# A change to a kernel

A Trainium2 kernel in raw Bass. Each change is traced through the code before it is run; then its result is given, and at the end why.

## The inputs

From the reference program:

~~~python
kernel_name = 'mk_sandwich_d1_jaxref_r4_d1c13b'
_drawn_inputs = setup_inputs
def setup_inputs(seed: int=0):
    np.random.seed(seed)
    _w = jnp.asarray
    def _L0_attn_setup():
        import jax, jax.numpy as jnp
        import numpy as np
        EMBED_DIM = 512
        NUM_HEADS = 16
        HEAD_DIM = EMBED_DIM // NUM_HEADS
        WINDOW = 128
        THETA = 10000.0
        def _rope_cos_sin(seq_len, dim, dtype):
            inv_freq = 1.0 / THETA ** (jnp.arange(0, dim, 2, dtype=jnp.float32) / dim)
            t = jnp.arange(seq_len, dtype=jnp.float32)
            angles = t[:, None] * inv_freq[None, :]
            angles = jnp.repeat(angles, 2, axis=-1)
            return (jnp.cos(angles).astype(dtype), jnp.sin(angles).astype(dtype))
        def _rotate_half(x):
            x2 = x.reshape(*x.shape[:-1], x.shape[-1] // 2, 2)
            rot = jnp.stack([-x2[..., 1], x2[..., 0]], axis=-1)
            return rot.reshape(x.shape)
        key = jax.random.key(seed)
        k1, k2, k3, k4 = jax.random.split(key, 4)
        x = jax.random.normal(k1, (2, 512, EMBED_DIM), dtype=jnp.float32)
        scale = 1.0 / np.sqrt(EMBED_DIM)
        W_qkv = jax.random.normal(k2, (EMBED_DIM, 3 * EMBED_DIM), dtype=jnp.float32) * scale
        W_out = jax.random.normal(k3, (EMBED_DIM, EMBED_DIM), dtype=jnp.float32) * scale
        b_out = jax.random.normal(k4, (EMBED_DIM,), dtype=jnp.float32) * 0.01
        return {'x': x, 'W_qkv': W_qkv, 'W_out': W_out, 'b_out': b_out}
    _L0_attn_in = _L0_attn_setup()
    def _L0_ffn_setup():
        import jax, jax.numpy as jnp
        import numpy as np
        D_MODEL = 512
        D_EXPERT = 2048
        EPS = 1e-08
        def ternary_quant(w):
            scale = jnp.mean(jnp.abs(w)) + EPS
            q = jnp.clip(jnp.round(w / scale), -1.0, 1.0) * scale
            return w + jax.lax.stop_gradient(q - w)
        key = jax.random.key(seed)
        k_x, k_up, k_gate, k_down = jax.random.split(key, 4)
        std_in = 1.0 / np.sqrt(D_MODEL)
        std_exp = 1.0 / np.sqrt(D_EXPERT)
        return {'x': jax.random.normal(k_x, (4, 512, D_MODEL), dtype=jnp.float32), 'W_up': jax.random.normal(k_up, (D_EXPERT, D_MODEL), dtype=jnp.float32) * std_in, 'W_gate': jax.random.normal(k_gate, (D_EXPERT, D_MODEL), dtype=jnp.float32) * std_in, 'W_down': jax.random.normal(k_down, (D_MODEL, D_EXPERT), dtype=jnp.float32) * std_exp}
    _L0_ffn_in = _L0_ffn_setup()
    _d = {'L0_attn_x': _L0_attn_in['x'], 'L0_attn_W_qkv': _L0_attn_in['W_qkv'], 'L0_attn_W_out': _L0_attn_in['W_out'], 'L0_attn_b_out': _L0_attn_in['b_out'], 'L0_ffn_W_up': _L0_ffn_in['W_up'], 'L0_ffn_W_gate': _L0_ffn_in['W_gate'], 'L0_ffn_W_down': _L0_ffn_in['W_down']}
    _x0 = _d['L0_attn_x']
    _d['L0_attn_x'] = jax.random.normal(jax.random.fold_in(jax.random.key(seed), 1), (2, 2048, 512), dtype=_x0.dtype)
    del _x0
    return _d
def setup_inputs(seed=0):
    import zlib
    import numpy as np
    out = dict(_drawn_inputs(seed))
    spreads = {}
    factors = {}
    for name, (base, spread) in spreads.items():
        noise = np.random.default_rng([zlib.crc32(name.encode()), seed]).standard_normal(out[name].shape)
        drawn = base * np.exp(spread * noise) if base else spread * noise
        out[name] = jnp.asarray(drawn.astype(out[name].dtype))
    for name, factor in factors.items():
        out[name] = (out[name] * factor).astype(out[name].dtype)
    return out
~~~

## The kernel

This version passes the check below. Parts that the changes do not touch are left out, as marked.

~~~python
from contextlib import ExitStack
import numpy as np
import concourse.bass as bass
from concourse import mybir
P = 128
F32 = mybir.dt.float32
F16 = mybir.dt.float16
I32 = mybir.dt.int32
ALU = mybir.AluOpType
ACT = mybir.ActivationFunctionType
AX = mybir.AxisListType
D = 512
H = 16
HD = D // H
# ... lines 15 to 17 left out
TOK = BATCH * SEQ
MT = 512
NM = TOK // MT
TT = MT // P
DC = D // P
NG = H // 4
STEPS = TT * 2
UNITS = NG * STEPS
PER_BATCH = SEQ // MT
EPS = 1e-5
QKV_SCALE = 32.0
P_SCALE = 2.0 ** 14
XN_SCALE = 2.0 ** 10
# ... lines 31 to 77 stand in the diff
        for step in self.steps:
            for kind, idx, _ in step:
                if (kind, idx) not in self.jobs:
                    self.jobs.append((kind, idx))
        for job in self.jobs:
            self.ends[max(s for s, step in enumerate(self.steps) for p in step if p[:2] == job)].append(job)
FIRST, MIDDLE, LAST = Plan(False, True), Plan(True, True), Plan(True, False)
assert len(MIDDLE.jobs) % 2 == 0 and FIRST.jobs[-2:] == MIDDLE.jobs[-2:]
def jobs_before(plan, i):
    if plan is FIRST:
        return len(BEFORE)
    return len(BEFORE) + len(FIRST.jobs) - len(MIDDLE.jobs) + i * len(MIDDLE.jobs)
# ... lines 90 to 101 stand in the diff
    engine.wait_ge(semaphore, value)
def worked_out(engine, *values):
    return [v if isinstance(v, int) else engine.snap(engine.to_reg(v)) for v in values]
def settled(engine, semaphore):
    engine.wait_ge(semaphore, 1)
def layer(nc, x, w_qkv, w_out, b_out, w_up, w_gate, w_down, cos_t, sin_t, bands, ident_in, out):
    with ExitStack() as whole:
        X = whole.enter_context(nc.sbuf_tensor("X", [P, NM * TT, D], F32))
        ident = whole.enter_context(nc.sbuf_tensor("ident", [P, P], F32))
        minus_half = whole.enter_context(nc.sbuf_tensor("minus_half", [P, TT], F32))
        attention(nc, X, ident, minus_half, x, w_qkv, w_out, b_out, cos_t, sin_t, bands, ident_in)
        ffn(nc, X, ident, minus_half, w_up, w_gate, w_down, out)
def attention(nc, X, ident, minus_half, x, w_qkv, w_out, b_out, cos_t, sin_t, bands, ident_in):
    with ExitStack() as ctx:
        def sb(name, shape, dt=F32):
            return ctx.enter_context(nc.sbuf_tensor(name, shape, dt))
        def ps(name):
            return ctx.enter_context(nc.psum_tensor(name, [P, 512], F32))
        def sem(name):
            return ctx.enter_context(nc.semaphore(name))
        W = sb("W", [P, 3, DC, D])
        Wo = sb("Wo", [P, DC, D])
# ... lines 124 to 129 left out
        xnT = sb("xnT", [P, DC, MT])
# ... lines 131 to 134 left out
        st_y = sb("st_y", [P, TT, 6])
        mv_y = sb("mv_y", [P, TT, 2])
        var_y = sb("var_y", [P, TT])
        rstd_y = sb("rstd_y", [P, TT])
        rot = sb("rot", [P, 2, MT])
        swp = sb("swp", [P, 2, MT])
        split = sb("split", [P, 2, 2, MT], F16)
# ... lines 142 to 145 left out
        Vp = sb("Vp", [P, 2, TT, 4, 2 * HD], F16)
        Vc = sb("Vc", [P, H, 2 * HD], F16)
        prob = sb("prob", [P, 4, 2, 2 * P])
        peak = sb("peak", [P, 4, 2])
        rsum = sb("rsum", [P, 2, 4])
        rinv = sb("rinv", [P, 2, 4])
# ... lines 152 to 158 stand in the diff
        wmax, wmax_all, p2, p2_inv, p2_sq = (sb(n, [P, 1]) for n in ("wmax", "wmax_all", "p2", "p2_inv", "p2_sq"))
        p2_bits = sb("p2_bits", [P, 1], I32)
        w_scale, neg_score_scale, o_scale = (sb(n, [P, 1]) for n in ("w_scale", "neg_score_scale", "o_scale"))
        spill = nc.dram_tensor("spill", [2, 2, P, MT], F16).ap()
        S_ps = [ps("S0"), ps("S1")]
        PT_ps = [ps("PT0"), ps("PT1")]
        O_ps = [ps("O0"), ps("O1")]
        J_ps = [ps("J0"), ps("J1")]
        x0_in, x1_in, x_rest_in, w_in, wo_in = sem("x0_in"), sem("x1_in"), sem("x_rest_in"), sem("w_in"), sem("wo_in")
        const_in, bias_in, table_in, band0_in = sem("const_in"), sem("bias_in"), sem("table_in"), sem("band0_in")
        q_spilled, k_spilled, q_packed, k_packed = sem("q_spilled"), sem("k_spilled"), sem("q_packed"), sem("k_packed")
# ... lines 170 to 174 left out
        job_full = sem("job_full")
        cos_done, swap_done, vT_done, v_hi_done, v_lo_done = (
            sem("cos_done"), sem("swap_done"), sem("vT_done"), sem("v_hi_done"), sem("v_lo_done"))
        xnT_done, oT_done, y_copied = sem("xnT_done"), sem("oT_done"), sem("y_copied")
        sin_done, rot_done, r_hi_done, r_lo_done = sem("sin_done"), sem("rot_done"), sem("r_hi_done"), sem("r_lo_done")
        k_carried, v_carried = sem("k_carried"), sem("v_carried")
        x_stats, x_mv, x_var, x_rstd, xn_done = sem("x_stats"), sem("x_mv"), sem("x_var"), sem("x_rstd"), sem("xn_done")
        y_stats, y_mv, y_var, y_rstd = sem("y_stats"), sem("y_mv"), sem("y_var"), sem("y_rstd")
        z_done, x1_done = sem("z_done"), sem("x1_done")
        def emptied(engine, job, i):
            kind, idx = job
            i = tile_of(job, i)
            if kind in ("Q", "K"):
                at_least(engine, swap_done, 2 * (i * NG + idx) + (1 if kind == "Q" else 2))
            elif kind == "V":
                at_least(engine, vT_done, i * NG + idx + 1)
            elif kind == "VT":
                at_least(engine, v_lo_done, i * NG + idx + 1)
            elif kind == "OT":
                at_least(engine, oT_done, i * NG + idx + 1)
            elif kind == "T":
                at_least(engine, xnT_done, i * DC + idx + 1)
            elif kind == "Y":
                at_least(engine, y_copied, i * TT + idx + 1)
        block = ctx.enter_context(nc.Block())
        @block.sync
        def _(sp):
            x_tiles = x.rearrange("b (n p) d -> p (b n) d", p=P)
            sp.dma_start(X[:, 0:TT, :], x_tiles[:, 0:TT, :]).then_inc(x0_in, 16)
            sp.dma_start(W[:], w_qkv.rearrange("s (c p) n -> p s c n", p=P)).then_inc(w_in, 16)
            sp.dma_start(ident[:], ident_in).then_inc(const_in, 16)
            sp.dma_start(band[:], bands[1]).then_inc(const_in, 16)
            sp.dma_start(cosT[:], cos_t[0]).then_inc(table_in, 16)
            sp.dma_start(sinT[:], sin_t[0]).then_inc(table_in, 16)
            sp.dma_start(band0[:], bands[0]).then_inc(band0_in, 16)
            sp.dma_start(X[:, TT:2 * TT, :], x_tiles[:, TT:2 * TT, :]).then_inc(x1_in, 16)
            sp.dma_start(Wo[:], w_out.rearrange("(c p) n -> p c n", p=P)).then_inc(wo_in, 16)
            sp.dma_start(bias_bc[:], b_out.rearrange("(a n) -> a n", a=1).to_broadcast([P, D])).then_inc(bias_in, 16)
            sp.dma_start(X[:, 2 * TT:, :], x_tiles[:, 2 * TT:, :]).then_inc(x_rest_in, 16)
            def pack(i, g):
# ... lines 215 to 238 stand in the diff
                used = worked_out(sp, i * UNITS + (NG - 1) * STEPS + 2)[0]
                sp.wait_ge(cos_done, rotations)
# ... lines 241 to 252 stand in the diff
            macro_tile(NM - 1, LAST)
        @block.gpsimd
        def _(pool):
            pool.memset(minus_half[:], -0.5).then_inc(set_up, 1)
            pool.memset(Kc[:], 0.0).then_inc(set_up, 1)
            pool.memset(Vc[:], 0.0).then_inc(set_up, 1)
            pool.wait_ge(set_up, 3)
            def rstd_of_x(i):
                moments = worked_out(pool, TT * (i + 1))[0]
                settled(pool, set_up)
                pool.wait_ge(x_mv, moments)
# ... lines 264 to 276 stand in the diff
                    pool.wait_ge(swap_done, n + a + 1)
                    pool.tensor_tensor(swp[:, a, :], swp[:, a, :], sinT[:], ALU.mult).then_inc(sin_done, 1)
                def add(a):
                    pool.wait_ge(cos_done, n + a + 1)
                    pool.wait_ge(sin_done, n + a + 1)
                    pool.tensor_tensor(rot[:, a, :], rot[:, a, :], swp[:, a, :], ALU.add).then_inc(rot_done, 1)
                def low(a):
                    pool.wait_ge(r_hi_done, n + a + 1)
                    pool.tensor_tensor(split[:, a, 1], rot[:, a, :], split[:, a, 0], ALU.subtract).then_inc(r_lo_done, 1)
                times_sin(0)
                add(0)
                times_sin(1)
# ... lines 289 to 321 stand in the diff
                kind, g = job
                n = tile_of(job, i) * NG + g
                if kind == "V":
                    act.wait_ge(job_full, number + 1)
                    nc.scalar.activation(vT[:], J_ps[bank][:], ACT.Copy).then_inc(vT_done, 1)
                elif kind == "VT":
                    act.wait_ge(job_full, number + 1)
                    at_least(act, av_done, (n - 1) * STEPS)
                    at_least(act, v_carried, n - 1)
                    nc.scalar.activation(Vp[:, g % 2, :, :, 0:HD],
                                         J_ps[bank][:].rearrange("p (t h d) -> p t h d", t=TT, h=4),
                                         ACT.Copy).then_inc(v_hi_done, 1)
                elif kind == "OT":
                    act.wait_ge(job_full, number + 1)
                    nc.scalar.activation(oT[:, g, :], J_ps[bank][:], ACT.Copy).then_inc(oT_done, 1)
                elif kind == "T":
                    act.wait_ge(job_full, number + 1)
                    nc.scalar.activation(xnT[:, g, :], J_ps[bank][:], ACT.Copy).then_inc(xnT_done, 1)
            def rotated_high(job, i):
                kind, g = job
                a = "QK".index(kind)
                n = tile_of(job, i) * NG + g
                act.wait_ge(rot_done, 2 * n + a + 1)
                at_least(act, (q_spilled, k_spilled)[a], 16 * n)
                nc.scalar.activation(split[:, a, 0], rot[:, a, :], ACT.Copy).then_inc(r_hi_done, 1)
            def exp(i, u):
                act.wait_ge(logit_done, i * UNITS + u + 1)
                if u % 2 == 0:
                    at_least(act, o_inv, i * (UNITS // 2) + u // 2 - 1)
# ... lines 351 to 356 left out
            def p_high(i, u):
                act.wait_ge(pt_done, i * UNITS + u + 1)
                at_least(act, av_done, i * UNITS + u - 1)
                nc.scalar.activation(p_hi[:, u % 2, :, :],
                                     PT_ps[u % 2][:].rearrange("p (a k) -> p a k", a=4),
                                     ACT.Copy, scale=P_SCALE).then_inc(p_hi_done, 1)
            def macro_tile(i, plan):
                for u in range(UNITS):
                    if u + 1 < UNITS or plan is not LAST:
                        exp(i, u + 1)
# ... lines 367 to 380 stand in the diff
                macro_tile(i, MIDDLE)
            macro_tile(NM - 1, LAST)
            done = jobs_before(LAST, NM - 1) + len(LAST.jobs)
            empty(AFTER[0], NM, done, done % 2)
        @block.vector
        def _(dve):
            def layer_norm_stats(i, t):
                x_row = X[:, bass.ds(i * TT + t, 1), :]
                nc.vector.bn_stats(st_x[:, t, :], x_row).then_inc(x_stats, 1)
            def layer_norm_moments(i):
                counts = worked_out(dve, *(i * TT + t + 1 for t in range(TT)))
                for t in range(TT):
                    settled(dve, x0_in)
                    dve.wait_ge(x_stats, counts[t])
                    nc.vector.bn_aggr(mv_x[:, t, :], st_x[:, t, :]).then_inc(x_mv, 1)
            def layer_norm(i, t):
                dve.wait_ge(x_rstd, i + 1)
                x_row = X[:, bass.ds(i * TT + t, 1), :]
                nc.vector.tensor_scalar(xn[:, t:t + 1, :], x_row, mv_x[:, t, 0:1], rstd_x[:, t:t + 1],
                                        ALU.subtract, ALU.mult).then_inc(xn_done, 1)
            def empty(job, i, number, bank):
                kind, g = job
                tile = tile_of(job, i)
                n = tile * NG + g
                if kind in ("Q", "K"):
                    a = 0 if kind == "Q" else 1
                    dve.wait_ge(job_full, number + 1)
                    dve.wait_ge(table_in, 32 * (tile + 1))
                    at_least(dve, r_lo_done, 2 * n + a - 1)
                    nc.vector.tensor_tensor(rot[:, a, :], J_ps[bank][:], cosT[:], ALU.mult).then_inc(cos_done, 1)
                    nc.vector.stream_shuffle(swp[:, a, :], J_ps[bank][:],
                                             [d ^ 1 for d in range(HD)]).then_inc(swap_done, 1)
                elif kind == "VT":
                    dve.wait_ge(v_hi_done, n + 1)
                    nc.vector.tensor_tensor(Vp[:, g % 2, :, :, HD:2 * HD],
                                            J_ps[bank][:].rearrange("p (t h d) -> p t h d", t=TT, h=4),
                                            Vp[:, g % 2, :, :, 0:HD], ALU.subtract).then_inc(v_lo_done, 1)
                elif kind == "Y":
                    dve.wait_ge(job_full, number + 1)
                    nc.vector.tensor_tensor(y_sb[:, g, :], J_ps[bank][:], bias_bc[:], ALU.add).then_inc(y_copied, 1)
            def logits(i, u):
                first_tile = u // 2 % TT == 0
                scored, transposed, bands_in = worked_out(
                    dve, i * UNITS + u + 1, i * UNITS + u - 3, 16 * (i + 1 + u // UNITS))
                settled(dve, x0_in)
                dve.wait_ge(score_done, scored)
                at_least(dve, pt_done, transposed)
                if first_tile and u % 2 == 0:
                    dve.wait_ge(band0_in, bands_in)
                for h in range(2):
                    e = nc.vector.tensor_tensor_reduce(
                        out=prob[:, u % 4, h, :], in0=S_ps[u % 2][:, h * 2 * P:(h + 1) * 2 * P],
                        in1=(band0 if first_tile else band)[:], scale=neg_score_scale[:], scalar=3.0e38,
                        op0=ALU.add, op1=ALU.min, accum_out=peak[:, u % 4, h:h + 1])
                e.then_inc(logit_done, 1)
            def p_low(i, u):
                dve.wait_ge(p_hi_done, i * UNITS + u + 1)
                at_least(dve, av_done, i * UNITS + u - 1)
# ... lines 439 to 445 stand in the diff
                nc.vector.tensor_reduce(
                    o_raw[:, k % 2, :, :],
                    O_ps[k % 2][:, 0:4 * 2 * HD].rearrange("p (h s d) -> p h d s", h=4, s=2),
                    AX.X, ALU.add).then_inc(o_read, 1)
# ... lines 450 to 458 stand in the diff
                nc.vector.tensor_copy(Kc[:, 4 * g:4 * g + 4, :], Kp[:, g % 2, :, MT - P:MT]).then_inc(k_carried, 1)
            def carry_v(i, g):
                dve.wait_ge(av_done, (i * NG + g) * STEPS + 2)
                nc.vector.tensor_copy(Vc[:, 4 * g:4 * g + 4, :], Vp[:, g % 2, TT - 1, :, :]).then_inc(v_carried, 1)
# ... lines 463 to 486 stand in the diff
                    if u + 2 < UNITS or plan is not LAST:
                        logits(i, u + 2)
                    for job in plan.ends[u]:
                        n = plan.jobs.index(job)
# ... lines 491 to 522 stand in the diff
            layer_norm_moments(0)
            for t in range(TT):
                layer_norm(0, t)
            dve.wait_ge(w_in, 16)
            nc.vector.tensor_reduce(wmax[:], W[:].rearrange("p s c n -> p (s c n)"), AX.X, ALU.max,
                                    apply_absolute_value=True).then_inc(wmax_done, 1)
            dve.wait_ge(wmax_spread, 1)
# ... lines 530 to 536 left out
            nc.vector.tensor_scalar(o_scale[:], p2[:], 1.0 / (QKV_SCALE * P_SCALE), None, ALU.mult).then_inc(scales, 1)
            dve.wait_ge(scales, 4)
            nc.vector.tensor_scalar(w_scale[:], p2_inv[:], QKV_SCALE, None, ALU.mult).then_inc(scales, 1)
            nc.vector.tensor_scalar(neg_score_scale[:], p2_sq[:], -float(np.float32(HD ** -0.5)) / QKV_SCALE ** 2,
# ... lines 541 to 547 left out
            for n, job in enumerate(BEFORE):
                empty(job, -1, n, n % 2)
            logits(0, 0)
            logits(0, 1)
            macro_tile(0, FIRST)
            with dve.Fori(1, NM - 1) as i:
# ... lines 554 to 566 stand in the diff
        def _(pe):
            def score(i, u):
                g, t, pair = u // STEPS % NG, u // 2 % TT, u % 2
                if u % STEPS == 0:
                    n = i * NG + u // STEPS
                    pe.wait_ge(q_packed, 64 * (n + 1))
                    pe.wait_ge(k_packed, 64 * (n + 1))
                at_least(pe, logit_done, i * UNITS + u - 1)
# ... lines 575 to 586 left out
            def transpose_probs(i, u):
                pe.wait_ge(exp_done, i * UNITS + u + 1)
                at_least(pe, p_lo_done, i * UNITS + u - 1)
# ... lines 590 to 593 left out
            def weighted_values(i, u):
                g, t, pair = u // STEPS, u // 2 % TT, u % 2
                tile = i * (UNITS // 2) + u // 2
                if u % STEPS == 0:
                    pe.wait_ge(v_lo_done, i * NG + g + 1)
                pe.wait_ge(p_lo_done, i * UNITS + u + 1)
                if pair == 0:
                    at_least(pe, o_read, tile - 1)
                for h in range(2):
                    head = 2 * pair + h
                    dst = O_ps[u // 2 % 2][:, head * 2 * HD:(head + 1) * 2 * HD]
                    for n, (key_tile, part) in enumerate(((0, p_hi), (1, p_hi), (0, p_lo), (1, p_lo))):
# ... lines 606 to 611 left out
            def work(piece, i, bank):
                kind, g, chunks = piece
                i = tile_of((kind, g), i)
                dst = J_ps[bank]
                e = None
                if kind in ("Q", "K", "V"):
                    s = "QKV".index(kind)
                    if 0 in chunks:
                        pe.wait_ge(xnT_done, DC * (i + 1))
                    for c in chunks:
                        e = pe.matmul(dst[:], W[:, s, c, g * P:(g + 1) * P], xnT[:, c, :],
                                      start=(c == 0), stop=(c == DC - 1))
                    return e if DC - 1 in chunks else None
                if kind == "Y":
                    if 0 in chunks:
                        pe.wait_ge(oT_done, NG * (i + 1))
                    for c in chunks:
                        e = pe.matmul(dst[:], oT[:, c, g * P:(g + 1) * P], Wo[:, c, :],
                                      start=(c == 0), stop=(c == NG - 1))
                    return e if NG - 1 in chunks else None
                if kind == "VT":
                    pe.wait_ge(vT_done, i * NG + g + 1)
# ... lines 634 to 640 stand in the diff
                for t in range(TT):
                    e = pe.transpose(dst[:, t * P:(t + 1) * P], src[t], ident[:])
                return e
            def fill(piece, i, plan):
                n = plan.jobs.index(piece[:2])
                if 0 in piece[2] or not piece[2]:
                    if n >= 2:
                        emptied(pe, plan.jobs[n - 2], i)
                    elif plan is FIRST:
                        emptied(pe, BEFORE[n - 2], -1)
                    else:
                        emptied(pe, MIDDLE.jobs[n - 2], i - 1)
                e = work(piece, i, bank_of(plan, n))
                if e is not None:
                    e.then_inc(job_full, 1)
            def macro_tile(i, plan):
                for u in range(UNITS):
                    if u + 2 < UNITS or plan is not LAST:
# ... lines 659 to 664 left out
                    elif plan is not FIRST:
                        weighted_values(i - 1, UNITS - 1)
# ... lines 667 to 671 left out
            for n, job in enumerate(BEFORE):
                if n >= 2:
                    emptied(pe, BEFORE[n - 2], -1)
                work((*job, whole_jobs.get(job[0], ())), -1, n % 2).then_inc(job_full, 1)
# ... lines 676 to 683 left out
            for n, job in enumerate(AFTER):
                before = (LAST.jobs + AFTER)[len(LAST.jobs) + n - 2]
                emptied(pe, before, NM if before in AFTER and n >= 2 else NM - 1)
                work((*job, whole_jobs.get(job[0], ())), NM, (done + n) % 2).then_inc(job_full, 1)
def ffn(nc, X, ident, minus_half, w_up, w_gate, w_down, out):
    FC = F // P
    with ExitStack() as ctx:
        def sb(name, shape, dt=F32):
            return ctx.enter_context(nc.sbuf_tensor(name, shape, dt))
# ... lines 693 to 708 left out
        z_sb = sb("fz_sb", [P, TT, D])
        o_sb = sb("o_sb", [P, TT, D])
        st_x, mv_x = sb("fst_x", [P, TT, 6]), sb("fmv_x", [P, TT, 2])
        st_y, mv_y = sb("fst_y", [P, TT, 6]), sb("fmv_y", [P, TT, 2])
        var_x, rstd_x = sb("fvar_x", [P, TT]), sb("frstd_x", [P, TT])
        var_y, pow_y, rstd_y = sb("fvar_y", [P, TT]), sb("fpow_y", [P, TT]), sb("frstd_y", [P, TT])
        def ps(name):
            return ctx.enter_context(nc.psum_tensor(name, [P, 512], F32))
        def sem(name):
            return ctx.enter_context(nc.semaphore(name))
# ... lines 719 to 726 left out
        y_copied, y_stats, y_mv, y_var, y_pow, y_rstd, z_done, o_done = (
# ... lines 728 to 733 left out
        def _(sp):
            out_tiles = out.rearrange("b (n p) d -> p (b n) d", p=P)
            def store(m):
                finished, at = worked_out(sp, TT * (m + 1), m * TT)
                sp.wait_ge(o_done, finished)
                sp.dma_start(out_tiles[:, bass.ds(at, TT), :], o_sb[:]).then_inc(stored, 16)
# ... lines 740 to 742 left out
            sp.wait_ge(stored, 16 * NM)
        @block.gpsimd
        def _(pool):
            def rstd_of_x(m):
                moments = worked_out(pool, TT * (m + 1))[0]
                settled(pool, x_mv)
                pool.wait_ge(x_mv, moments)
                pool.tensor_scalar(var_x[:], mv_x[:, :, 1], EPS, None, ALU.add).then_inc(x_var, 1)
                pool.wait_ge(x_var, m + 1)
                pool.tensor_tensor(rstd_x[:], var_x[:], minus_half[:], ALU.pow).then_inc(x_rstd, 1)
            def finish(m):
                moments, uses = worked_out(pool, TT * (m + 1), m + 1)
                settled(pool, x_mv)
                pool.wait_ge(y_mv, moments)
                pool.tensor_scalar(var_y[:], mv_y[:, :, 1], y_scale_sq[:], EPS, ALU.mult, ALU.add).then_inc(y_var, 1)
                pool.wait_ge(y_var, m + 1)
                pool.tensor_tensor(pow_y[:], var_y[:], minus_half[:], ALU.pow).then_inc(y_pow, 1)
                settled(pool, x_mv)
                pool.wait_ge(y_pow, uses)
                pool.tensor_scalar(rstd_y[:], pow_y[:], y_scale[:], None, ALU.mult).then_inc(y_rstd, 1)
                at_least(pool, stored, 16 * m)
                for t in range(TT):
                    pool.wait_ge(z_done, TT * m + t + 1)
                    pool.tensor_tensor(o_sb[:, t:t + 1, :], X[:, bass.ds(m * TT + t, 1), :], z_sb[:, t:t + 1, :],
                                       ALU.add).then_inc(o_done, 1)
# ... lines 768 to 775 left out
        def _(act):
# ... lines 777 to 781 left out
            def transposed(m, chunks=range(DC)):
                for k in chunks:
                    act.wait_ge(xt_done, m * DC + k + 1)
# ... lines 785 to 811 left out
        def _(dve):
            def statistics(m):
                for t in range(TT):
                    nc.vector.bn_stats(st_x[:, t, :], X[:, bass.ds(m * TT + t, 1), :]).then_inc(x_stats, 1)
                counts = worked_out(dve, *(m * TT + t + 1 for t in range(TT)))
                for t in range(TT):
                    settled(dve, x_stats)
                    dve.wait_ge(x_stats, counts[t])
                    nc.vector.bn_aggr(mv_x[:, t, :], st_x[:, t, :]).then_inc(x_mv, 1)
            def layer_norm(m, t):
                dve.wait_ge(x_rstd, m + 1)
                nc.vector.tensor_scalar(xn[:, t:t + 1, :], X[:, bass.ds(m * TT + t, 1), :], mv_x[:, t, 0:1],
                                        rstd_x[:, t:t + 1], ALU.subtract, ALU.mult).then_inc(xn_done, 1)
            def transposed(m, chunks=range(DC)):
                for k in chunks:
                    dve.wait_ge(xT_hi_done, m * DC + k + 1)
# ... lines 828 to 844 left out
            def y_statistics(m):
                for t in range(TT):
                    dve.wait_ge(y_copied, m * TT + t + 1)
                    nc.vector.bn_stats(st_y[:, t, :], y_sb[:, t, :]).then_inc(y_stats, 1)
                counts = worked_out(dve, *(m * TT + t + 1 for t in range(TT)))
                for t in range(TT):
                    settled(dve, x_stats)
                    dve.wait_ge(y_stats, counts[t])
                    nc.vector.bn_aggr(mv_y[:, t, :], st_y[:, t, :]).then_inc(y_mv, 1)
            def y_normalise(m, t):
                dve.wait_ge(y_rstd, m + 1)
                nc.vector.tensor_scalar(z_sb[:, t, :], y_sb[:, t, :], mv_y[:, t, 0:1], rstd_y[:, t:t + 1],
                                        ALU.subtract, ALU.mult).then_inc(z_done, 1)
# ... lines 858 to 890 left out
        def _(pe):
            def up_gate(m, c):
# ... lines 893 to 895 left out
                for w, dst, done in ((up_q, U_ps[c % 2], up_done), (gate_q, G_ps[c % 2], gate_done)):
                    for k in range(DC):
                        if c == 0:
                            pe.wait_ge(xT_lo_done, DC * m + max(k, 1) + 1)
# ... lines 900 to 938 left out
def quantise(nc, ternary, w_mean, sig_scale, y_scale, y_scale_sq, weights):
# ... lines 940 to 942 left out
    with ExitStack() as ctx:
        def sb(name, shape, dt=F32):
            return ctx.enter_context(nc.sbuf_tensor(name, shape, dt))
# ... lines 946 to 972 left out
        def _(dve):
            nc.vector.memset(ones[:], 1.0).then_inc(ones_set, 1)
            for n in range(3):
# ... lines 976 to 980 left out
                nc.vector.tensor_reduce(total[:, n:n + 1], sum_ps[:, n, :], AX.X, ALU.add).then_inc(total_done, 1)
                dve.wait_ge(total_done, n + 1)
                nc.vector.tensor_scalar(w_mean[:, n:n + 1], total[:, n:n + 1], 1.0 / COUNT, 1e-8,
                                        ALU.mult, ALU.add).then_inc(mean_done, 1)
# ... lines 985 to 1044 left out
~~~

## The check

Each version is built for the chip and then run in the instruction-level simulator with its race detector on. The run must end, and the outputs must be finite and agree with the reference within bounds. A version can fail by a data race, a semaphore race, a deadlock, NaN or inf, wrong values, a read of memory that it has not written, or a refusal by the build. The simulator fills memory that was never written with NaN and refuses most reads of bytes that still belong to an earlier tile. The race detector takes semaphore waits and drains, with what follows from them, as order. Queue order serves between TensorE's matmuls and transposes, except in the row-tile case below; on another engine it does not order a compute instruction's write after an earlier compute instruction's read, whatever the distance. It also counts as data races, when nothing orders them, two engines on one PSUM bank and 32-partition quadrant, reads included; two matmuls from different row tiles of one tiling mode into one bank and quadrant; and two Pool instructions in which different Q7 cores both read or both write the same 16 partitions, the cores being counted from each operand's start partition. A wait on an engine's compute instruction covers its earlier compute instructions. Most reads of SBUF or PSUM bytes last written under another tensor's name are refused, padding included.

## Change 1, to the kernel above

~~~diff
--- before.py
+++ after.py
@@ -31,47 +31,53 @@
 H_SCALE = 2.0 ** -3
 NEG = -1.0e38
 FILLER = [
-    [("Q", 1, (0, 1, 2))],
-    [("Q", 1, (3,)), ("K", 1, (0, 1))],
-    [("K", 1, (2, 3)), ("OT", 3, ())],
-    [("V", 1, (0, 1, 2))],
-    [("V", 1, (3,)), ("Y", 0, (0, 1))],
-    [("Y", 0, (2, 3)), ("Y", 1, (0,))],
-    [("Y", 1, (1, 2, 3))],
-    [("VT", 1, ())],
-    [("Q", 2, (0, 1, 2))],
-    [("Q", 2, (3,)), ("K", 2, (0, 1))],
-    [("K", 2, (2, 3)), ("Y", 2, (0,))],
-    [("Y", 2, (1, 2, 3))],
-    [("V", 2, (0, 1, 2))],
-    [("V", 2, (3,)), ("Y", 3, (0,))],
-    [("Y", 3, (1, 2, 3))],
-    [("VT", 2, ())],
-    [("OT", 0, ()), ("Q", 3, (0, 1))],
-    [("Q", 3, (2, 3))],
-    [("K", 3, (0, 1)), ("OT", 1, ())],
+    [("V", 1, (0, 1))],
+    [("V", 1, (2, 3))],
+    [("OT", 3, ()), ("VT", 1, ())],
+    [("Y", 0, (0, 1))],
+    [("Y", 0, (2, 3)), ("Q", 2, (0,))],
+    [("Q", 2, (1, 2, 3))],
+    [("K", 2, (0, 1))],
+    [("K", 2, (2, 3))],
+    [("V", 2, (0, 1))],
+    [("V", 2, (2, 3))],
+    [("VT", 2, ()), ("Y", 1, (0,))],
+    [("Y", 1, (1, 2))],
+    [("Y", 1, (3,)), ("Q", 3, (0,))],
+    [("Q", 3, (1, 2, 3))],
+    [("K", 3, (0, 1))],
     [("K", 3, (2, 3))],
     [("V", 3, (0, 1, 2))],
-    [("V", 3, (3,)), ("T", 0, ())],
-    [("T", 1, ()), ("T", 2, ())],
-    [("T", 3, ()), ("VT", 3, ())],
-    [("Q", 0, (0, 1))],
-    [("Q", 0, (2, 3))],
-    [("K", 0, (0, 1)), ("OT", 2, ())],
-    [("K", 0, (2, 3))],
+    [("V", 3, (3,)), ("Y", 2, (0, 1))],
+    [("VT", 3, ()), ("Y", 2, (2, 3))],
+    [("T", 0, ()), ("T", 1, ())],
+    [("T", 2, ()), ("T", 3, ())],
+    [("Q", 0, (0, 1, 2))],
+    [("Q", 0, (3,)), ("K", 0, (0,))],
+    [("K", 0, (1, 2, 3))],
     [("V", 0, (0, 1, 2))],
-    [("V", 0, (3,))],
-    [],
-    [("VT", 0, ())],
+    [("V", 0, (3,)), ("Y", 3, (0, 1))],
+    [("VT", 0, ()), ("Y", 3, (2, 3))],
+    [("OT", 0, ()), ("OT", 1, ())],
+    [("OT", 2, ()), ("Q", 1, (0, 1))],
+    [("Q", 1, (2, 3))],
+    [("K", 1, (0, 1))],
+    [("K", 1, (2, 3))],
 ]
-BEFORE = [("T", k) for k in range(DC)] + [("Q", 0), ("K", 0), ("V", 0), ("VT", 0)]
+BEFORE = ([("T", k) for k in range(DC)]
+          + [("Q", 0), ("K", 0), ("V", 0), ("VT", 0), ("Q", 1), ("K", 1)])
 AFTER = [("OT", 3)] + [("Y", t) for t in range(TT)]
+def is_ahead(job):
+    kind, idx = job
+    return kind == "T" or kind in ("V", "VT") and idx == 0 or kind in ("Q", "K") and idx <= 1
+def is_behind(job):
+    return job[0] == "Y" or job == ("OT", 3)
 class Plan:
     def __init__(self, of_previous, of_next):
         def kept(job):
-            if job[0] == "Y" or job == ("OT", 3):
+            if is_behind(job):
                 return of_previous
-            return of_next or not (job[0] == "T" or job[0] in ("Q", "K", "V", "VT") and job[1] == 0)
+            return of_next or not is_ahead(job)
         self.steps = [[p for p in step if kept(p[:2])] for step in FILLER]
         self.jobs = []
         self.ends = [[] for _ in self.steps]
@@ -90,12 +96,7 @@
 def bank_of(plan, n):
     return (len(BEFORE) + (0 if plan is FIRST else len(FIRST.jobs)) + n) % 2
 def tile_of(job, i):
-    kind, idx = job
-    if kind == "Y" or job == ("OT", 3):
-        return i - 1
-    if kind == "T" or kind in ("Q", "K", "V", "VT") and idx == 0:
-        return i + 1
-    return i
+    return i - 1 if is_behind(job) else i + 1 if is_ahead(job) else i
 def at_least(engine, semaphore, value):
     if isinstance(value, int) and value <= 0:
         return
@@ -152,7 +153,7 @@
         p_hi = sb("p_hi", [P, 2, 4, P], F16)
         p_lo = sb("p_lo", [P, 2, 4, P], F16)
         o_raw = sb("o_raw", [P, 2, 4, HD])
-        o_n = sb("o_n", [P, 2, TT, 4, HD])
+        o_n = sb("o_n", [P, NG, TT, 4, HD])
         oT = sb("oT", [P, NG, MT])
         y_sb = sb("y_sb", [P, TT, D])
         z_sb = sb("z_sb", [P, TT, D])
@@ -215,24 +216,25 @@
                 n = i * NG + g
                 q_split, k_split, packed_before, written, scored, carried = worked_out(
                     sp, 2 * n + 1, 2 * n + 2, 64 * n, 16 * (n + 1), (n - 1) * STEPS, n - 1)
-                for a, (ready, packed, spilled) in enumerate(((q_split, q_packed, q_spilled),
-                                                              (k_split, k_packed, k_spilled))):
-                    sp.wait_ge(r_lo_done, ready)
-                    at_least(sp, packed, packed_before)
-                    sp.dma_start(spill[a].rearrange("s p t -> p s t"), split[:, a]).then_inc(spilled, 16)
+                sp.wait_ge(r_lo_done, q_split)
+                at_least(sp, q_packed, packed_before)
+                sp.dma_start(spill[0].rearrange("s p t -> p s t"), split[:, 0]).then_inc(q_spilled, 16)
                 sp.wait_ge(q_spilled, written)
                 at_least(sp, score_done, scored)
                 for row, part in enumerate((0, 0, 1, 1)):
                     sp.dma_start(Qp[row * HD:(row + 1) * HD, g % 2],
                                  spill[0, part].rearrange("(h d) t -> d h t", h=4)).then_inc(q_packed, 16)
+                sp.wait_ge(r_lo_done, k_split)
+                at_least(sp, k_packed, packed_before)
+                sp.dma_start(spill[1].rearrange("s p t -> p s t"), split[:, 1]).then_inc(k_spilled, 16)
                 sp.wait_ge(k_spilled, written)
                 at_least(sp, k_carried, carried)
                 for row, part in enumerate((0, 1, 0, 1)):
                     sp.dma_start(Kp[row * HD:(row + 1) * HD, g % 2],
                                  spill[1, part].rearrange("(h d) t -> d h t", h=4)).then_inc(k_packed, 16)
             def macro_tile(i, plan):
-                for g in range(1, NG):
-                    pack(i, g)
+                pack(i, 2)
+                pack(i, 3)
                 if plan is LAST:
                     return
                 rotations, next_tile = worked_out(sp, 2 * NG * (i + 1), i + 1)
@@ -241,12 +243,14 @@
                 sp.wait_ge(sin_done, rotations)
                 sp.dma_start(cosT[:], row(cos_t, next_tile)).then_inc(table_in, 16)
                 sp.dma_start(sinT[:], row(sin_t, next_tile)).then_inc(table_in, 16)
+                pack(i + 1, 0)
                 sp.wait_ge(logit_done, used)
                 sp.dma_start(band0[:], row(bands, next_tile)).then_inc(band0_in, 16)
-                pack(i + 1, 0)
+                pack(i + 1, 1)
             def row(t, n):
                 return t[bass.ds(n, 1)].rearrange("a p k -> (a p) k")
             pack(0, 0)
+            pack(0, 1)
             macro_tile(0, FIRST)
             with sp.Fori(1, NM - 1) as i:
                 macro_tile(i, MIDDLE)
@@ -264,13 +268,15 @@
                 pool.tensor_scalar(var_x[:], mv_x[:, :, 1], EPS, None, ALU.add).then_inc(x_var, 1)
                 pool.wait_ge(x_var, i + 1)
                 pool.tensor_tensor(rstd_x[:], var_x[:], minus_half[:], ALU.pow).then_inc(x_rstd, 1)
-            def rstd_of_y(i):
-                moments = worked_out(pool, TT * (i + 1))[0]
+            def rstd_of_y(i, t):
+                n = i * TT + t + 1
+                moments = worked_out(pool, n)[0]
                 settled(pool, set_up)
                 pool.wait_ge(y_mv, moments)
-                pool.tensor_scalar(var_y[:], mv_y[:, :, 1], EPS, None, ALU.add).then_inc(y_var, 1)
-                pool.wait_ge(y_var, i + 1)
-                pool.tensor_tensor(rstd_y[:], var_y[:], minus_half[:], ALU.pow).then_inc(y_rstd, 1)
+                pool.tensor_scalar(var_y[:, t:t + 1], mv_y[:, t, 1:2], EPS, None, ALU.add).then_inc(y_var, 1)
+                pool.wait_ge(y_var, n)
+                pool.tensor_tensor(rstd_y[:, t:t + 1], var_y[:, t:t + 1], minus_half[:, t:t + 1],
+                                   ALU.pow).then_inc(y_rstd, 1)
             def rotate(i, g):
                 n = 2 * (i * NG + g)
                 def times_sin(a):
@@ -289,33 +295,35 @@
                 low(0)
                 add(1)
                 low(1)
-            def residual(i):
-                for t in range(TT):
-                    pool.wait_ge(z_done, TT * i + t + 1)
-                    row = X[:, bass.ds(i * TT + t, 1), :]
-                    pool.tensor_tensor(row, row, z_sb[:, t:t + 1, :], ALU.add).then_inc(x1_done, 1)
+            def residual(i, t):
+                pool.wait_ge(z_done, TT * i + t + 1)
+                row = X[:, bass.ds(i * TT + t, 1), :]
+                pool.tensor_tensor(row, row, z_sb[:, t:t + 1, :], ALU.add).then_inc(x1_done, 1)
             def macro_tile(i, plan):
-                rotate(i, 1)
-                rotate(i, 2)
-                if plan is not LAST:
-                    rstd_of_x(i + 1)
-                if plan is not FIRST:
-                    rstd_of_y(i - 1)
-                rotate(i, 3)
-                if plan is not FIRST:
-                    residual(i - 1)
-                if plan is not LAST:
-                    rotate(i + 1, 0)
+                for g in range(NG):
+                    if plan is not LAST and g == 1:
+                        rstd_of_x(i + 1)
+                    if plan is not FIRST:
+                        rstd_of_y(i - 1, g)
+                    if g < 2:
+                        rotate(i, g + 2)
+                    elif plan is not LAST:
+                        rotate(i + 1, g - 2)
+                    if plan is not FIRST:
+                        residual(i - 1, g)
             rstd_of_x(0)
             pool.wait_ge(wmax_done, 1)
             pool.partition_all_reduce(wmax_all[:], wmax[:], P, bass.bass_isa.ReduceOp.max).then_inc(wmax_spread, 1)
             rotate(0, 0)
+            rotate(0, 1)
             macro_tile(0, FIRST)
             with pool.Fori(1, NM - 1) as i:
                 macro_tile(i, MIDDLE)
             macro_tile(NM - 1, LAST)
-            rstd_of_y(NM - 1)
-            residual(NM - 1)
+            for t in range(TT):
+                rstd_of_y(NM - 1, t)
+            for t in range(TT):
+                residual(NM - 1, t)
         @block.scalar
         def _(act):
             def empty(job, i, number, bank):
@@ -367,14 +375,21 @@
                     for job in plan.ends[u]:
                         n = plan.jobs.index(job)
                         empty(job, i, jobs_before(plan, i) + n, bank_of(plan, n))
-                    for job in plan.ends[u - 2] if u >= 2 else []:
+                    if u >= 2:
+                        rotations = [(job, i) for job in plan.ends[u - 2]]
+                    else:
+                        rotations = [(job, i - 1) for job in MIDDLE.ends[u - 2]] if plan is not FIRST else []
+                    for job, of in rotations:
                         if job[0] in ("Q", "K"):
-                            rotated_high(job, i)
+                            rotated_high(job, of)
                     p_high(i, u)
             for n, job in enumerate(BEFORE):
                 empty(job, -1, n, n % 2)
-            rotated_high(("Q", 0), -1)
-            rotated_high(("K", 0), -1)
+                if job == ("V", 0):
+                    rotated_high(("Q", 0), -1)
+                    rotated_high(("K", 0), -1)
+            rotated_high(("Q", 1), -1)
+            rotated_high(("K", 1), -1)
             exp(0, 0)
             macro_tile(0, FIRST)
             with act.Fori(1, NM - 1) as i:
@@ -439,7 +454,7 @@
                 nc.vector.scalar_tensor_tensor(p_lo[:, u % 2, :, :],
                                                PT_ps[u % 2][:].rearrange("p (a k) -> p a k", a=4), P_SCALE,
                                                p_hi[:, u % 2, :, :], ALU.mult, ALU.subtract).then_inc(p_lo_done, 1)
-            def normalise(i, k, ot_full):
+            def normalise(i, k, plan=None):
                 tile = i * (UNITS // 2) + k
                 g, t = k // TT, k % TT
                 dve.wait_ge(av_done, 2 * tile + 2)
@@ -450,9 +465,11 @@
                 nc.vector.reciprocal(rinv[:, k % 2, :], rsum[:, k % 2, :]).then_inc(o_inv, 1)
                 dve.wait_ge(o_read, tile + 1)
                 dve.wait_ge(o_inv, tile + 1)
-                at_least(dve, job_full, ot_full)
+                if t == 0 and plan is not FIRST:
+                    before = jobs_before(plan, i)
+                    dve.wait_ge(job_full, before + plan.jobs.index(("OT", 3)) + 1 if g == NG - 1 else before)
                 nc.vector.scalar_tensor_tensor(
-                    o_n[:, g % 2, t, :, :], o_raw[:, k % 2, :, :], o_scale[:],
+                    o_n[:, g, t, :, :], o_raw[:, k % 2, :, :], o_scale[:],
                     rinv[:, k % 2, :].unsqueeze(2).to_broadcast([P, 4, HD]), ALU.mult, ALU.mult).then_inc(o_norm, 1)
             def carry_k(i, g):
                 dve.wait_ge(score_done, (i * NG + g) * STEPS + 2)
@@ -463,24 +480,15 @@
             def y_statistics(i, t):
                 dve.wait_ge(y_copied, i * TT + t + 1)
                 nc.vector.bn_stats(st_y[:, t, :], y_sb[:, t, :]).then_inc(y_stats, 1)
-            def y_moments(i):
-                counts = worked_out(dve, *(i * TT + t + 1 for t in range(TT)))
-                for t in range(TT):
-                    settled(dve, x0_in)
-                    dve.wait_ge(y_stats, counts[t])
-                    nc.vector.bn_aggr(mv_y[:, t, :], st_y[:, t, :]).then_inc(y_mv, 1)
+            def y_moments(i, t):
+                stats = worked_out(dve, i * TT + t + 1)[0]
+                settled(dve, x0_in)
+                dve.wait_ge(y_stats, stats)
+                nc.vector.bn_aggr(mv_y[:, t, :], st_y[:, t, :]).then_inc(y_mv, 1)
             def y_normalise(i, t):
-                dve.wait_ge(y_rstd, i + 1)
+                dve.wait_ge(y_rstd, i * TT + t + 1)
                 nc.vector.tensor_scalar(z_sb[:, t, :], y_sb[:, t, :], mv_y[:, t, 0:1], rstd_y[:, t:t + 1],
                                         ALU.subtract, ALU.mult).then_inc(z_done, 1)
-            def ot_number(i, plan, g):
-                if g == 0:
-                    if plan is FIRST:
-                        return 0
-                    before = FIRST.jobs if plan is FIRST else MIDDLE.jobs
-                    return jobs_before(plan, i) - len(before) + before.index(("OT", 2)) + 1
-                job = ("OT", 3) if g == 1 else ("OT", g - 2)
-                return jobs_before(plan, i) + plan.jobs.index(job) + 1 if job in plan.jobs else 0
             def macro_tile(i, plan):
                 for u in range(UNITS):
                     g, s = u // STEPS, u % STEPS
@@ -491,32 +499,30 @@
                         empty(job, i, jobs_before(plan, i) + n, bank_of(plan, n))
                     p_low(i, u)
                     if u % 2 == 0 and u > 0:
-                        normalise(i, u // 2 - 1, ot_number(i, plan, (u // 2 - 1) // TT))
+                        normalise(i, u // 2 - 1, plan)
                     if u == 0 and plan is not FIRST:
-                        last_tile = UNITS // 2 - 1
-                        before = FIRST if plan is FIRST else MIDDLE
-                        normalise(i - 1, last_tile, jobs_before(plan, i) - len(before.jobs) + before.jobs.index(("OT", 1)) + 1)
+                        normalise(i - 1, UNITS // 2 - 1)
                     if s == 3:
                         carry_k(i, g)
                     if s == 5:
                         carry_v(i, g)
                     if plan is not LAST:
-                        if u in (8, 9, 10, 11):
-                            if u == 8:
+                        if 4 <= u < 4 + TT:
+                            if u == 4:
                                 dve.wait_ge(x1_in if plan is FIRST else x_rest_in, 16)
-                            layer_norm_stats(i + 1, u - 8)
-                        if u == 12:
+                            layer_norm_stats(i + 1, u - 4)
+                        if u == 8:
                             layer_norm_moments(i + 1)
-                        if u in (16, 17, 18, 19):
-                            layer_norm(i + 1, u - 16)
-                    if plan is not FIRST:
-                        for kind, t in (plan.ends[u - 1] if u else []):
-                            if kind == "Y":
+                        if 12 <= u < 12 + TT:
+                            layer_norm(i + 1, u - 12)
+                    for t in range(TT):
+                        if ("Y", t) in plan.jobs:
+                            end = next(e for e, jobs in enumerate(plan.ends) if ("Y", t) in jobs)
+                            if u == end + 1:
                                 y_statistics(i - 1, t)
-                        if u == 15:
-                            y_moments(i - 1)
-                        if u in (20, 21, 22, 23):
-                            y_normalise(i - 1, u - 20)
+                                y_moments(i - 1, t)
+                            if u == end + 3:
+                                y_normalise(i - 1, t)
             dve.wait_ge(x0_in, 16)
             for t in range(TT):
                 layer_norm_stats(0, t)
@@ -554,13 +560,13 @@
                 macro_tile(i, MIDDLE)
             macro_tile(NM - 1, LAST)
             i = NM - 1
-            normalise(i, UNITS // 2 - 1, jobs_before(LAST, i) + LAST.jobs.index(("OT", 1)) + 1)
+            normalise(i, UNITS // 2 - 1)
             done = jobs_before(LAST, i) + len(LAST.jobs)
             for n, job in enumerate(AFTER):
                 empty(job, NM, done + n, (done + n) % 2)
                 if job[0] == "Y":
                     y_statistics(i, job[1])
-            y_moments(i)
+                    y_moments(i, job[1])
             for t in range(TT):
                 y_normalise(i, t)
         @block.tensor
@@ -634,7 +640,7 @@
                     src = [vT[:, t * P:(t + 1) * P] for t in range(TT)]
                 elif kind == "OT":
                     pe.wait_ge(o_norm, (i * NG + g + 1) * TT)
-                    src = [o_n[:, g % 2, t].rearrange("p h d -> p (h d)") for t in range(TT)]
+                    src = [o_n[:, g, t].rearrange("p h d -> p (h d)") for t in range(TT)]
                 else:
                     pe.wait_ge(xn_done, (i + 1) * TT)
                     src = [xn[:, t, g * P:(g + 1) * P] for t in range(TT)]
~~~

### Trace

1. Hunks in order.
   - FILLER is reordered. BEFORE grows to 10 jobs (Q1 and K1 added). `is_ahead` and `is_behind` now drive `Plan` and `tile_of`.
   - `o_n` goes from 2 to NG slots, +2×TT×4×HD×4 = 4096 bytes per partition.
   - SP `pack` does all of Q and then all of K. It packs groups 2, 3, next 0 and next 1.
   - Pool does `rstd_of_y` and `residual` per row t, with `rotate` two groups ahead.
   - ScalarE `rotated_high` carries over from the previous tile's last two steps.
   - VectorE `normalise` has a new `job_full` wait. `y_moments` and `y_normalise` are per row, and the layer norm moves to u=4..15.
   - TensorE reads `o_n[:, g, t]`.

2. Job lists. In order of first appearance, MIDDLE is V1, OT3, VT1, Y0, Q2, K2, V2, VT2, Y1, Q3, K3, V3, Y2, VT3, T0, T1, T2, T3, Q0, K0, V0, Y3, VT0, OT0, OT1, OT2, Q1, K1. That is 28, an even count, and FIRST also ends with Q1, K1, so the assert holds. FIRST has 23 jobs, so `jobs_before(MIDDLE, 1)` = 10+23-28+28 = 33. The bank of job n is (33+n)%2, which matches the alternation. LAST has 18.

3. BEFORE at start. Q1 is n=8 and reuses V0's bank after `vT_done` 1. K1 is n=9 and follows VT0's `v_lo_done` 1. VectorE's Q1 waits for `r_lo_done` 2·1+0-1 = 1. Pool reaches that after `r_hi_done` 1, which ScalarE gives right after emptying V0. VT0 comes later on ScalarE, so no cycle forms.

4. `pack`. For n=1, `scored` and `carried` are 0 and skipped. For pack(i+1, 1), n = 4(i+1)+1, so `scored` = 32(i+1), which is every score of tile i. Group 1 of tile i+1 is first scored at its u=8, so time remains. The K transfer still follows the score wait in SP's order, and `sp.wait_ge(r_lo_done, k_split)` guards its source.

5. Carried rotations. Could K1, which ends at step 31, lose its high half? At u=0 and u=1 the index `u - 2` gives `MIDDLE.ends[-2]` and `[-1]`, and `rotated_high(job, i - 1)` resolves to tile i through `tile_of`. FIRST is covered by the two calls after BEFORE. This closes.

6. `o_n`. Slot g at t=0 waits for `before`, which covers OT0 to OT2 of the previous tile. For g=3 the wait is `before` + 2, past OT3. Does `plan=None` break `plan.jobs`? Those calls have k=15, so t=3 and `if t == 0 and ...` stops first.

7. Per-row y chain. `mv_y[:, t, 1:2]`, `var_y[:, t:t + 1]` and `minus_half[:, t:t + 1]` are all [P,1] in SBUF, which Pool can access. Rewriting `z_sb[:, t]` a tile later is ordered, because `y_rstd` for that row comes from Pool after the earlier `residual`. Rewriting `rstd_y` follows Pool's wait on `z_done`. VectorE at u=15 waits for `y_rstd` of row 1, which Pool issues after `rotate(i, 2)`. That needs ScalarE's step 9, which needs logits only up to 10, issued by VectorE at u=8. No cycle.

8. FILLER steps checked for `job_full` order. TensorE increments once per finished job, while consumers wait for `number + 1`, the number being the index by first appearance. Do jobs finish in that order? Steps 17 and 18 read `("V", 3, (3,)), ("Y", 2, (0, 1))` and then `("VT", 3, ()), ("Y", 2, (2, 3))`. Y2 is n=12 and VT3 is n=13, but VT3's transposes finish between Y2's chunks 1 and 2. For i=1, `jobs_before` is 33: after V3 `job_full` is 45, VT3 makes it 46, and Y2's last matmul makes it 47.

9. VectorE's `empty` for Y2 at u=18 has number 45 and executes `dve.wait_ge(job_full, number + 1)`, which is 46. VT3's increment meets that, while matmuls c=2 and c=3 of Y2 are still to come. The next line reads `J_ps[bank][:]` with bank (33+12)%2 = 1, the bank those matmuls write. ScalarE's VT3 waits for 47 and is merely late.

10. The earlier FILLER also interleaved: K3 (0,1), OT1, K3 (2,3). There OT1 ended at step 18 and K3 at step 19. ScalarE's `empty` of OT1 at step 18 waited for the larger count, which was K3's completion, and then issued `p_high(18)`. VectorE's `p_low(18)` waited for that before its step 19 emptied K3. So that order was closed through ScalarE one step earlier. Here both jobs end in step 18.

11. Does anything else order VectorE behind Y2's last matmuls? Before emptying Y2 at u=18 it has done `p_low(i, 17)`, covering ScalarE through step 17, whose `job_full` wait was V3's 45. It has also done `logits(i, 20)`, waiting for `score_done` of unit 20. TensorE's step body starts with the guard `if u + 2 < UNITS or plan is not LAST:`. The lines after it are left out, but the guard's `u + 2` matches the score lookahead, so that score stands ahead of the fills in step 18. ScalarE's step-18 wait for 47 reaches VectorE only after Y2 is emptied, with the `dve.wait_ge(v_hi_done, n + 1)` of VT3: Y2 precedes VT3 in `plan.ends[18]`. `Y` itself has no further wait. Nothing orders the pair.

12. The same shape recurs with Y3 (0,1) at step 25, then VT0 and Y3 (2,3) at step 26. FIRST drops the Y jobs, so the first trip is clean and the fault arrives in tile 1 at step 18.

13. Consequence. The Trainium skill's PSUM page says a TensorE write and a VectorE read on one bank and quadrant at the same time collide, and that colliding reads return wrong data. A partial sum in `y_sb` would also give wrong values, but the missing order itself is what the detector meets.

14. Weighing: the rotation lookahead, packing, `o_n` and per-row norm changes close on the printed lines. The swapped completion of Y2 and VT3 leaves VectorE's read of bank 1 unordered with TensorE's accumulation, whatever the timing. One unseen support is where the score stands inside a TensorE step. The forecast is a data race on the J PSUM bank, ahead of any value comparison.

Verdict before the run: it fails with a data race (chance of passing: 5 in 100).

### Result

The version failed with a data race.

~~~text
PsumBankConflict: PSUM bank conflict (core 0): DVE READ(J1) and the earlier PE WRITE(J1) both use PSUM bank 7, partitions 0-31, and nothing orders them: the earlier instruction is PE instruction #914 and engine DVE is only synchronized with PE instructions through #912.
Prior Instruction I-5161 :  PE Matmult out=[dt.float32@J1_set:[[512, 128], [1, 512]]] in=[dt.float32@Wo_set+1536:[[2048, 128], [1, 512]], dt.float32@oT_set+1792:[[2048, 128], [1, 128]]] start_tensor_calc=False stop_tensor_calc=True tile_size=(128, 128) tile_position=(0, 0)  update:S[job_full]++1
Current Instruction I-2930 : DVE TensorTensor wait:S[job_full]>=R[DVE_tmp_2927] out=[dt.float32@y_sb_set+1024:[[2048, 128], [1, 512]]] in=[dt.float32@J1_set:[[512, 128], [1, 512]], dt.float32@bias_bc_set:[[512, 128], [1, 512]]] op=AluOpType.add  update:S[y_copied]++1
~~~

## Trying a fix

Steps 8 to 12 found it. The message's J1 is bank (33+12)%2 = 1; `start_tensor_calc=False stop_tensor_calc=True` marks Y2's last matmul, PE instruction #914, while DVE is synchronized only through #912. The repair makes completions follow job numbers, for VT3 and equally for VT0.

~~~diff
--- before.py
+++ after.py
@@ -50,5 +50,5 @@
     [("V", 3, (0, 1, 2))],
     [("V", 3, (3,)), ("Y", 2, (0, 1))],
-    [("VT", 3, ()), ("Y", 2, (2, 3))],
+    [("Y", 2, (2, 3)), ("VT", 3, ())],
     [("T", 0, ()), ("T", 1, ())],
     [("T", 2, ()), ("T", 3, ())],
@@ -58,5 +58,5 @@
     [("V", 0, (0, 1, 2))],
     [("V", 0, (3,)), ("Y", 3, (0, 1))],
-    [("VT", 0, ()), ("Y", 3, (2, 3))],
+    [("Y", 3, (2, 3)), ("VT", 0, ())],
     [("OT", 0, ()), ("OT", 1, ())],
     [("OT", 2, ()), ("Q", 1, (0, 1))],
~~~

For i=1, Y2 now raises `job_full` to 46 and VT3 to 47, so each consumer's `number + 1` names its own job; Y3 and VT0 likewise. Job lists, banks, end steps and memory stay the same. No other job in FILLER is interrupted by another. VT3 still needs only V3's `vT_done`, so no new cycle appears. The remaining risk is a second fault behind the first, in the carried rotations or the per-row chain of later tiles, whose printed waits close. Chance of passing: 88 in 100.

The patched version passed the check.

The run confirms both swapped steps together; the VT0 and Y3 swap was not tested alone, and the patched version was not run on a chip. The loop that hands a step's pieces to `fill` is left out. That it takes them in list order rests on the message, which orders VectorE behind PE instruction #912 but not behind Y2's last matmul, #914. The patch cures the fault: each `number + 1` now names its own job's completion, which the split K3 and K0 of the earlier `FILLER` did not have. It keeps the whole change and adds no wait, giving up only the place of the two transposes ahead of Y2's and Y3's last chunks.

## Why change 1 failed

The deciding rule comes from the code's counting: `Plan` numbers jobs by first appearance, while `job_full` counts completions without naming the job, so a wait for `number + 1` stands for a job only if jobs finish in the order of their numbers. Before the change ScalarE's wait one step earlier protected the split jobs. A chip would be harmed: VectorE may read a partial sum, and the Trainium skill's PSUM page says such overlap raises `PSUM_COLLISION` with wrong data.

The trace in hindsight. The forecast was right, and step 9 decided it. Step 11 rested on left-out lines for the place of the score inside a TensorE step; the message settles that doubt, since the order it reports for VectorE stops short of the last matmul. Step 12's second fault, Y3 with VT0, was never reached by the failing run; the patched version reorders it too. The passing run also bears out in the simulator the closings of steps 3 to 7, since those lines are unchanged.

To carry over. When a schedule table is reordered and consumers wait on one shared completion counter, compare the order in which jobs finish with the order that numbers them. Where a job is split around another, find what else holds its reader back.
